# A change to a kernel

A Trainium2 kernel in raw Bass for eight cores. Each change is traced through the code before it is run; then its result is given, and at the end why.

## The inputs

From the reference program:

~~~python
kernel_name = 'mk_seq_preln_d1_jaxref_2048_707b64'
~~~

The reference program's inputs, by name, type and shape, before any split over the cores:

~~~text
L0_attn_x: float32 [4, 2048, 2048]
L0_attn_Wq: float32 [2048, 2048]
L0_attn_Wk: float32 [2048, 2048]
L0_attn_Wv: float32 [2048, 2048]
L0_attn_Wo: float32 [2048, 2048]
L0_attn_rms_w: float32 [2048]
L0_ffn_W1: float32 [8192, 2048]
L0_ffn_W2: float32 [2048, 8192]
L0_ffn_W3: float32 [8192, 2048]
~~~

## The kernel

This version passes the check below. Parts that the changes do not touch are left out, as marked.

~~~python
import itertools
import math
from contextlib import ExitStack
import numpy as np
import concourse.bass as bass
import concourse.mybir as mybir
from concourse.bass_utils import run_bass_kernel_spmd
F32 = mybir.dt.float32
BF16 = mybir.dt.bfloat16
AF = mybir.ActivationFunctionType
ALU = mybir.AluOpType
D = 2048
NH = 16
T = 1024
NTC = 8
C = 128
EPS = 1e-5
W2SCALE = 1.0 / math.sqrt(8192.0)
def _slopes():
    start = 2.0 ** (-(2.0 ** (-(math.log2(NH) - 3))))
    s = np.array([start * start ** i for i in range(NH)], dtype=np.float64)
    return np.exp(-s)
def _popcount_parity(a):
    v = a.copy()
    out = np.zeros_like(v)
# ... lines 26 to 29 left out
def rotary_tables(t0):
    freq = (1.0 / 1024.0) ** np.linspace(0.0, 1.0, 32)
    theta = np.arange(t0, t0 + T, dtype=np.float64)[:, None] * freq[None, :]
    theta = theta.reshape(NTC, C, 32).transpose(1, 0, 2).reshape(C, NTC * 32)
    return np.cos(theta).astype(np.float32), np.sin(theta).astype(np.float32)
def host_constants(core_id):
    import ml_dtypes
    r = _slopes()
    cosm, sinm = rotary_tables((core_id % 2) * T)
    cosp, sinp = rotary_tables((1 - core_id % 2) * T)
    idx = np.arange(C, dtype=np.float64)
    diff = idx[None, :] - idx[:, None]
    dmask = np.zeros((4, C, 4 * C))
    qdec = np.zeros((4, C, 4 * C))
    kd = np.zeros((C, NH))
    r128 = np.zeros((C, NH))
    for h in range(NH):
        g, cols = h // 4, slice(h % 4 * C, (h % 4 + 1) * C)
        dmask[g, :, cols] = np.where(diff >= 0, r[h] ** np.maximum(diff, 0.0), 0.0)
        qdec[g, :, cols] = (r[h] ** (idx + 1.0))[None, :]
        kd[:, h] = r[h] ** (C - 1.0 - idx)
# ... lines 51 to 61 stand in the diff
    nk, nm = K // 128, M // 128
    t = W.reshape(nk, 128, nm, 128).transpose(2, 1, 0, 3)
    return np.ascontiguousarray(t.reshape(nm, 128, nk * 128))
def tile_rhs(W):
    return np.ascontiguousarray(W.reshape(16, 128, 4, 512).transpose(2, 1, 0, 3).reshape(4, 128, 16 * 512))
def bitrev5(x):
    r = 0
    for b in range(5):
# ... lines 70 to 86 left out
def butterfly_plan():
# ... lines 88 to 92 left out
    for mi, m in enumerate(MORDER):
        level[m] = 0
        new = True
        while new:
            new = False
            for lv, bit in enumerate(LEVELS):
# ... lines 99 to 120 left out
def out_tiles():
    order = []
    for mblk in range(4):
# ... lines 124 to 132 left out
    for mblk in range(4):
        for i, (d, p) in enumerate(order[mblk]):
# ... lines 135 to 137 left out
def ahead(g, p, kind):
    if g == 0 and p < 3:
        return p + 3 * kind
    return 40 * g + 2 * p + kind
def own(g, m, kind):
    return 40 * g + 16 + 3 * m + kind
def outward(t, n):
    return 160 + 4 * t + n
# ... lines 146 to 158 left out
def turn_ahead(g, p):
    return 24 * g + p
def turn_own(g, m, q):
    return 24 * g + 8 + 2 * m + q
def build_program():
    nc = bass.Bass("TRN2", target_bir_lowering=False)
    s = Sems(nc)
    x_h = nc.dram_tensor("x", [T, D], F32, kind="ExternalInput")
    xa_h = nc.dram_tensor("xa", [T, D], F32, kind="ExternalInput")
    wq_h = nc.dram_tensor("wq_t", [4, 128, 8192], F32, kind="ExternalInput")
    wk_h = nc.dram_tensor("wk_t", [4, 128, 8192], F32, kind="ExternalInput")
    wv_h = nc.dram_tensor("wv_t", [4, 128, 8192], F32, kind="ExternalInput")
    wo_h = nc.dram_tensor("wo_t", [4, 128, 8192], F32, kind="ExternalInput")
# ... lines 172 to 188 stand in the diff
        with ExitStack() as st:
            if at:
                st.enter_context(nc.sbuf_tensor(f"under_{name}", [128, at // 2], BF16))
            return st.enter_context(nc.sbuf_tensor(name, [128, cols], dtype))
    def bank(name, cols, dtype, at):
        with ExitStack() as st:
            if at:
                st.enter_context(nc.psum_tensor(f"under_{name}", [128, at * 512], F32))
            return st.enter_context(nc.psum_tensor(name, [128, cols], dtype))
    xln = place("xln", 16 * T, BF16, 0)
    OT = place("OT", 16 * T, BF16, 32768)
    xlna = place("xlna", 16 * T, BF16, 65536)
    slotC, slotD, slotA, slotB = [place(f"slot{n}", 8192, BF16, 98304 + 16384 * i) for i, n in enumerate("CDAB")]
    slotE = place("slotE", 8192, BF16, 167936)
    WK, WV, WQ = (slotA, slotD, slotB, slotE), (slotB, slotE, slotC, slotA), (slotC, slotA, slotD, slotB)
# ... lines 204 to 210 stand in the diff
    qtok = place("qtok", 512, BF16, 190464)
    rotc = [place(f"rotc{i}", 256, F32, 191488 + 2048 * i) for i in range(2)]
    rots = [place(f"rots{i}", 256, F32, 192512 + 2048 * i) for i in range(2)]
    qkT = place("qkT", 1024, BF16, 195584)
    qdT = place("qdT", 512, BF16, 197632)
    stil = place("stil", 512, BF16, 198656)
    state = place("state", 512, F32, 199680)
    state_bf = place("state_bf", 512, BF16, 201728)
# ... lines 219 to 228 stand in the diff
    mv = [place(f"mv{i}", 2, F32, 210880 + 32 * i) for i in range(2)]
    lg = [place(f"lg{i}", 1, F32, 210944 + 32 * i) for i in range(2)]
    rstd = [place(f"rstd{i}", 1, F32, 211008 + 32 * i) for i in range(2)]
    omom = place("omom", 24 * NTC, F32, 211072)
    omv = place("omv", 2 * NTC, F32, 211840)
    oms = place("oms", NTC, F32, 211904)
    olg = place("olg", NTC, F32, 211936)
    orstd = place("orstd", NTC, F32, 211968)
    xs = [place(f"xs{i}", D, F32, at) for i, at in enumerate((167936, 131072, 139264, 147456))]
    xn2 = [place(f"xn2_{i}", D, BF16, 155648 + 4096 * i) for i in range(2)]
    hid = place("hid", 66 * T, BF16, 32768)
    wb1 = [place(f"wb1_{i}", 2048, BF16, at) for i, at in enumerate((176128, 167936))]
    wb3 = [place(f"wb3_{i}", 2048, BF16, at) for i, at in enumerate((180224, 172032))]
    gsil = [place(f"gsil{i}", T, BF16, 184320 + 2048 * i) for i in range(2)]
    htmp = [place(f"htmp{i}", T, BF16, 188416 + 2048 * i) for i in range(2)]
    w2land = [place(f"w2land{i}", 1024, F32, 192512 + 4096 * i) for i in range(4)]
    w2ring = [wb[i][:, 1024 * j: 1024 * (j + 1)] for wb, i in ((wb1, 0), (wb3, 0), (wb1, 1), (wb3, 1)) for j in range(2)]
    xpb = [t[:, :].bitcast(F32) for t in (gsil[0], gsil[1], htmp[0], htmp[1])]
# ... lines 247 to 255 stand in the diff
    def w2_tile(mblk, d, p):
        if mblk == 0 and d == 1 and p >= W2_RING:
            return xln[:, (p - W2_RING) * 512:(p - W2_RING + 1) * 512]
        return w2ring[p % W2_RING][:, d * 512:(d + 1) * 512]
    HALF = [slice(0, 512), slice(512, 1024)]
    HEAD = [slice(h * 128, (h + 1) * 128) for h in range(4)]
    def quarter(n):
        return slice(n * 512, (n + 1) * 512)
    def col(k, half):
        return slice(k * T + half * 512, k * T + (half + 1) * 512)
    def row(k):
        return slice(k * T, (k + 1) * T)
    def of_chunk(k, tc):
        return slice(k * T + tc * 128, k * T + (tc + 1) * 128)
# ... lines 270 to 276 left out
    def sync_program(e):
        def load_x(n):
            if n >= 2:
                e.wait_ge(s("ln1_normed"), n - 1)
            src = xa_h if n < 8 else x_h
            e.dma_start(out=xland[n % 2][:, :], in_=src.ap()[n % 8 * 128:(n % 8 + 1) * 128, :]
                        ).then_inc(s(f"x_landed{n % 2}"), 16)
        def load_tables(g):
            if g:
                e.wait_ge(s("masked"), 8 * g)
                e.wait_ge(s("q_decayed"), 8 * g)
                e.wait_ge(s("o_copied"), 8 * g)
# ... lines 289 to 300 stand in the diff
                e.wait_ge(s("scored"), i)
                e.wait_ge(s("q_decayed"), i)
            e.wait_ge(s("rotated"), turn_own(g, m, 0) + 1)
            e.wait_ge(s("proj_act"), SCALAR_READ[own(g, m, 0)])
            e.dma_start_transpose(out=qkT[:, 512:1024].rearrange("p (h t) -> p h t", h=4), in_=ktok[m % 2][:, :]
                                  ).then_inc(s("qk_placed"), 16)
            e.wait_ge(s("rotated"), turn_own(g, m, 1) + 1)
            e.wait_ge(s("proj_act"), SCALAR_READ[own(g, m, 2)])
            e.dma_start_transpose(out=qkT[:, 0:512].rearrange("p (h t) -> p h t", h=4), in_=qtok[:, :]
                                  ).then_inc(s("qk_placed"), 16)
        def turn_o(i):
            e.wait_ge(s("o_copied"), i + 1)
            at = i * 512
            e.dma_start_transpose(out=OT[:, at:at + 512].rearrange("p (h t) -> p h t", h=4), in_=otok[:, :]
# ... lines 315 to 347 stand in the diff
            elif gi >= 4:
                e.wait_ge(s("w2_combined"), gi - 3)
            e.dma_start(out=w2land[gi % 4][:, :], in_=w2_h.ap()[gi // 32, gi % 32]).then_inc(s(f"w2_landed{gi % 4}"), 16)
        for i in range(8):
            e.wait_ge(s(f"out_stored{i}"), 16 * 4)
    def gpsimd_program(e):
        def load_piece(src, block, c, dst, name):
            cut = slice(c * 2048, (c + 1) * 2048)
            e.dma_start(out=dst[:, cut], in_=src.ap()[block][:, cut]).then_inc(s(name), 16)
        def load_next(g, x):
            if g == 0 and 1 <= x <= 4:
                load_piece(wq_h, 0, x - 1, WQ[0], "wq_landed")
            if g and x < 4:
                if x == 0:
                    e.wait_ge(s("proj_mm"), own(g - 1, 7, 0) + 1)
                load_piece(wq_h, g, x, WQ[g], "wq_landed")
            first = 5 if g == 0 else 4
            if x == first and g:
                e.wait_ge(s("proj_mm"), own(g - 1, 7, 2) + 1)
# ... lines 367 to 374 left out
            if g == 3 and x == 8:
                e.wait_ge(s("proj_mm"), ahead(3, 7, 1) + 1)
# ... lines 377 to 380 left out
        def rotate(n, j, dst):
# ... lines 382 to 385 left out
            o = dst[:, :].rearrange("p (h s d) -> p h s d", h=4, s=2)
            e.tensor_add(o[:, :, 0, 0:32], c[:, :, 0, :], r[:, :, 1, :])
            e.tensor_sub(o[:, :, 1, 0:32], c[:, :, 1, :], r[:, :, 0, :]).then_inc(s("rotated"), 1)
        def carry(g, u):
            e.wait_ge(s("state_updated"), 15 * g + u + 1)
            if u >= 7:
                i = 8 * g + u - 7
                if i:
                    e.wait_ge(s("o_mm"), i)
                e.tensor_copy(state_bf[:, :], state[:, :]).then_inc(s("state_cast"), 1)
            if u < 14:
# ... lines 397 to 407 stand in the diff
                if p == 0 and g:
                    carry(g - 1, 14)
                load_next(g, p)
                if p >= 2:
                    e.wait_ge(s("state_mm"), 15 * g + p - 1)
                elif g and p == 1:
                    e.wait_ge(s("qk_placed"), 32 * 8 * g)
                elif g:
                    e.wait_ge(s("state_mm"), 15 * g)
                    e.wait_ge(s("qk_placed"), 32 * (8 * g - 1))
                rotate(turn_ahead(g, p), ahead(g, p, 0), ktok[p % 2])
# ... lines 419 to 421 left out
                elif p and (g or p > 2):
                    carry(g, p - 1)
            for m in range(8):
# ... lines 425 to 429 left out
                    e.wait_ge(s("qk_placed"), 32 * (8 * g + m - 1))
                rotate(turn_own(g, m, 0), own(g, m, 0), ktok[m % 2])
                if m == 0:
                    carry(g, 7)
                if 8 * g + m:
                    e.wait_ge(s("qk_placed"), 32 * (8 * g + m))
                rotate(turn_own(g, m, 1), own(g, m, 2), qtok)
# ... lines 437 to 443 stand in the diff
            else:
                e.wait_ge(s("gate_mm"), mi - 1)
            e.dma_start(out=wb1[mi % 2][:, :], in_=w1_h.ap()[MORDER[mi]]).then_inc(s(f"w1_landed{mi % 2}"), 16)
            if mi >= 2:
                e.wait_ge(s("lin_mm"), mi - 1)
            e.dma_start(out=wb3[mi % 2][:, :], in_=w3_h.ap()[MORDER[mi]]).then_inc(s(f"w3_landed{mi % 2}"), 16)
    def tensor_program(e):
        def project(j, lhs, rhs):
            if j >= 3:
                e.wait_ge(s("proj_vec"), VECTOR_READ[j - 3])
                e.wait_ge(s("proj_act"), SCALAR_READ[j - 3])
# ... lines 455 to 469 stand in the diff
                e.wait_ge(s("masked"), i)
            for h in range(4):
                mm = e.matmul(pS[:, HEAD[h]], qkT[:, (4 + h) * 128:(5 + h) * 128], qkT[:, HEAD[h]], start=True, stop=True)
            mm.then_inc(s("scored"), 1)
        def attend(i):
            g, m = i // 8, i % 8
            e.wait_ge(s("masked"), i + 1)
# ... lines 477 to 480 left out
            for h in range(4):
                e.matmul(pO[:, HEAD[h]], stil[:, HEAD[h]], vtok[m % 2][:, HEAD[h]], start=True, stop=False)
                mm = e.matmul(pO[:, HEAD[h]], qdT[:, HEAD[h]], state_bf[:, HEAD[h]], start=False, stop=True)
            mm.then_inc(s("o_mm"), 1)
        def add_to_state(g, u):
            if u < 8:
                e.wait_ge(s("rotated"), turn_ahead(g, u) + 1)
                e.wait_ge(s("proj_act"), SCALAR_READ[ahead(g, u, 0)])
                e.wait_ge(s("proj_vec"), VECTOR_READ[ahead(g, u, 1)])
            else:
                e.wait_ge(s("v_decayed"), 7 * g + u - 7)
                e.wait_ge(s("rotated"), turn_own(g, u - 8, 0) + 1)
                e.wait_ge(s("proj_act"), SCALAR_READ[own(g, u - 8, 0)])
            if 15 * g + u:
                e.wait_ge(s("state_updated"), 15 * g + u)
# ... lines 496 to 518 stand in the diff
                if g and p == 1:
# ... lines 520 to 527 stand in the diff
                if g and p == 0:
                    score(8 * g - 1)
# ... lines 530 to 542 stand in the diff
                if m >= 1:
                    attend(i - 1)
                    add_to_state(g, 8 + m - 1)
        for t in range(8):
            for n in range(4):
                if t == 0:
                    e.wait_ge(s(f"wo_landed{n}"), 64)
                if n == 0:
                    e.wait_ge(s("o_placed"), 16 * (24 + t + 1))
                project(outward(t, n), lambda h: OT[:, o_cell(h, t)], WO[n])
                if t == 0 and n == 1:
# ... lines 554 to 559 stand in the diff
                              xln[:, col(k, half)], start=(k == 0), stop=(k == 15))
            return mm
        def lin(mi, half):
            for k in range(16):
# ... lines 564 to 578 stand in the diff
            e.wait_ge(s("gated"), mi + 1)
            e.matmul(pg[mi % 2][:, HALF[0]], H128s[:, :], htmp[mi % 2][:, HALF[0]], start=True, stop=True)
            e.matmul(pg[mi % 2][:, HALF[1]], H128s[:, :], htmp[mi % 2][:, HALF[1]], start=True,
                     stop=True).then_inc(s("had_mm"), 1)
        for mi in range(1, 64):
            par = mi % 2
            e.wait_ge(s(f"w1_landed{par}"), 16 * (mi // 2 + 1))
            if mi >= 2:
                e.wait_ge(s("hid_evac"), mi - 1)
            else:
                e.wait_ge(s("proj_vec"), VECTOR_READ[outward(7, 3)])
            for k in range(16):
                for half in range(2):
                    mm = e.matmul(pg[par][:, HALF[half]], wb1[par][:, k * 128:(k + 1) * 128],
                                  xln[:, col(k, half)], start=(k == 0), stop=(k == 15))
            mm.then_inc(s("gate_mm"), 1)
            hadamard(mi - 1)
# ... lines 596 to 598 left out
            for k in range(16):
                for half in range(2):
                    mm = e.matmul(pl[par][:, HALF[half]], wb3[par][:, k * 128:(k + 1) * 128],
                                  xln[:, col(k, half)], start=(k == 0), stop=(k == 15))
            mm.then_inc(s("lin_mm"), 1)
        def out_mm(mblk, at, tc):
            d, p = OUT_TILES[mblk][at]
            hs = SLOT_OF[2 * p + d] * T + tc * 128
            return e.matmul(p8[tc][:, :], hid[:, hs:hs + 128], w2_tile(mblk, d, p), start=(at == 0), stop=(at == 63))
        def tile_ready(mblk, at):
            d, p = OUT_TILES[mblk][at]
            e.wait_ge(s("w2_combined"), 32 * mblk + p + 1)
            if mblk == 0:
                e.wait_ge(s("butterflies"), ENDED_BY[2 * p + d])
        for mblk in range(4):
            for at in range(4):
                tile_ready(mblk, at)
            for tc in ((4, 5, 0, 1, 6, 7, 2, 3) if mblk == 0 else range(8)):
                if mblk:
                    e.wait_ge(s("out_added"), (mblk - 1) * 8 + tc + 1)
                elif tc == 4:
                    e.wait_ge(s("hid_evac"), 63)
                elif tc == 0:
                    e.wait_ge(s("gated"), 63)
                elif tc == 6:
                    hadamard(63)
                elif tc == 2:
                    e.wait_ge(s("hid_evac"), 64)
                for at in range(4):
                    mm = out_mm(mblk, at, tc)
                    if tc == (3 if mblk == 0 else 7):
                        mm.then_inc(s("out_tiles"), 1)
            for at in range(4, 60):
                tile_ready(mblk, at)
                for tc in range(8):
# ... lines 634 to 637 left out
            for tc in range(8):
                for at in range(60, 64):
# ... lines 640 to 642 left out
                    elif at == 63:
                        mm.then_inc(s("out_banks"), 1)
    def scalar_program(e):
        def root(tag, n):
            e.wait_ge(s(f"{tag}_aggr"), n + 1)
            if n >= 2:
                e.wait_ge(s(f"{tag}_normed"), n - 1)
# ... lines 650 to 660 stand in the diff
        def copy_v(j, i):
            e.wait_ge(s("proj_mm"), j + 1)
            if i >= 2:
                e.wait_ge(s("o_mm"), i - 1)
            e.activation(out=vtok[i % 2][:, :], in_=pP[j % 3][:, :], func=AF.Copy).then_inc(s("proj_act"), 1)
# ... lines 666 to 702 stand in the diff
                    e.wait_ge(s("state_mm"), 15 * g + p - 1)
                elif g and p == 1:
                    e.wait_ge(s("qk_placed"), 32 * 8 * g)
                elif g:
# ... lines 707 to 718 stand in the diff
                pass_part(own(g, m, 0), ktok[m % 2])
# ... lines 720 to 743 stand in the diff
                         scale=W2SCALE).then_inc(s("hid_evac"), 1)
        for mi in range(64):
            par = mi % 2
            e.wait_ge(s("gate_mm"), mi + 1)
            if mi >= 2:
                e.wait_ge(s("gated"), mi - 1)
            e.activation(out=gsil[par][:, :], in_=pg[par][:, :], func=AF.Silu).then_inc(s("silu"), 1)
# ... lines 751 to 759 left out
        for mblk in range(4):
# ... lines 761 to 765 left out
                e.wait_ge(s("out_added"), mblk * 8 + tc + 1)
                e.dma_start(out=out_h.ap()[tc * 128:(tc + 1) * 128, quarter(mblk)], in_=xpb[tc]).then_inc(s(f"out_stored{tc}"), 16)
    def vector_program(e):
        def measure(tag, n, src, part):
            return e.bn_stats(mom[n % 2][:, 6 * part:6 * part + 6], src[:, quarter(part)])
        def gather_moments(tag, n):
            e.wait_ge(s(f"{tag}_measured"), n + 1)
# ... lines 773 to 784 stand in the diff
            e.wait_ge(s(f"x_landed{n % 2}"), 16 * (n // 2 + 1))
            for part in range(3):
                measure("ln1", n, xland[n % 2], part)
            measure("ln1", n, xland[n % 2], 3).then_inc(s("ln1_measured"), 1)
            gather_moments("ln1", n)
        def norm_x(n):
            norm("ln1", n, xn[n % 2], xland[n % 2])
        def rotary_products(n, j, cos, sin, tc):
            e.wait_ge(s("proj_mm"), j + 1)
            if n >= 2:
                e.wait_ge(s("rotated"), n - 1)
            src = rotated_part(pP[j % 3])
            for dst, tab in ((rotc[n % 2], cos), (rots[n % 2], sin)):
                mul = e.tensor_mul(dst[:, :].rearrange("p (x d) -> p x d", d=32), src,
                                   tab[:, tc * 32:(tc + 1) * 32].unsqueeze(1).broadcast_to([128, 8, 32]))
            mul.then_inc(s("proj_vec"), 1)
        def decay_v(g, x, src):
            return e.tensor_mul(vdec[x % 2][:, :].rearrange("p (h d) -> p h d", h=4), src[:, :].rearrange("p (h d) -> p h d", h=4),
                                kds[:, 4 * g:4 * g + 4].unsqueeze(2).broadcast_to([128, 4, 128]))
        def decay_v_ahead(g, p):
            j = ahead(g, p, 1)
            e.wait_ge(s("proj_mm"), j + 1)
            if p >= 2:
                e.wait_ge(s("state_mm"), 15 * g + p - 1)
            elif g:
                e.wait_ge(s("state_mm"), 15 * g)
            decay_v(g, p, pP[j % 3]).then_inc(s("proj_vec"), 1)
        def decay_v_own(g, m):
            e.wait_ge(s("proj_act"), SCALAR_READ[own(g, m, 1)])
# ... lines 814 to 831 left out
        def mask(i):
# ... lines 833 to 835 left out
            e.tensor_mul(stil[:, :], pS[:, :], dms[:, :]).then_inc(s("masked"), 1)
        def keep_o(i):
# ... lines 838 to 841 left out
            e.bn_stats(omom[:, 24 * m + 6 * g:24 * m + 6 * g + 6], pO[:, :])
            e.tensor_mul(otok[:, :], pO[:, :], rmss[:, :]).then_inc(s("o_copied"), 1)
        def mean_square_o(t):
            e.wait_ge(s("o_copied"), 24 + t + 1)
            e.bn_aggr(omv[:, 2 * t:2 * t + 2], omom[:, 24 * t:24 * t + 24]).then_inc(s("rms_aggr"), 1)
            e.wait_ge(s("rms_aggr"), t + 1)
            e.scalar_tensor_tensor(oms[:, t:t + 1], omv[:, 2 * t:2 * t + 1], omv[:, 2 * t:2 * t + 1], omv[:, 2 * t + 1:2 * t + 2],
                                   ALU.mult, ALU.add).then_inc(s("rms_mean"), 1)
        e.memset(eps_sb[:, :], EPS).then_inc(s("eps_set"), 1)
# ... lines 851 to 861 stand in the diff
        measure_x(4)
# ... lines 863 to 872 stand in the diff
                if g and p == 1:
# ... lines 874 to 890 stand in the diff
                if m >= 1:
                    decay_q(i - 1)
                if m < 7:
# ... lines 894 to 901 stand in the diff
                    update_state(g, 8 + m - 1)
                    if g == 3:
                        mean_square_o(m - 1)
        def measure_sum(t, n):
            e.wait_ge(s("proj_vec"), VECTOR_READ[outward(t, n)])
            m = measure("ln2", t, xs[t % 4], n)
            if n == 3:
                m.then_inc(s("ln2_measured"), 1)
        for t in range(8):
            for n in range(4):
                j = outward(t, n)
# ... lines 913 to 915 left out
                e.wait_ge(s("proj_mm"), j + 1)
# ... lines 917 to 925 left out
                if t and n == 0:
                    norm("ln2", t - 1, xn2[(t - 1) % 2], xs[(t - 1) % 4])
# ... lines 928 to 930 left out
            gather_moments("ln2", t)
        norm("ln2", 7, xn2[1], xs[3])
# ... lines 933 to 939 left out
        def combine(gi):
# ... lines 941 to 944 left out
            elif mblk == 0 and p < W2_RING:
                e.wait_ge(s("lin_mm"), 64)
            elif mblk == 0:
                e.wait_ge(s("out_tiles"), TILES_UPTO[0, 0, p - W2_RING])
            elif p < W2_RING:
# ... lines 950 to 956 left out
        for mi in range(64):
# ... lines 958 to 965 left out
            e.tensor_mul(htmp[par][:, :], gsil[par][:, :], pl[par][:, :]).then_inc(s("gated"), 1)
# ... lines 967 to 980 left out
        for mblk in range(4):
# ... lines 982 to 1001 left out
def host_prep(inputs):
    x = np.asarray(inputs["L0_attn_x"], dtype=np.float32)
    wq_t = tile_rhs(np.asarray(inputs["L0_attn_Wq"], dtype=np.float32))
    wk_t = tile_rhs(np.asarray(inputs["L0_attn_Wk"], dtype=np.float32))
    wv_t = tile_rhs(np.asarray(inputs["L0_attn_Wv"], dtype=np.float32))
    wo_t = tile_rhs(np.asarray(inputs["L0_attn_Wo"], dtype=np.float32))
    w1_t = tile_lhsT(np.ascontiguousarray(np.asarray(inputs["L0_ffn_W1"], dtype=np.float32).T))
    w3_t = tile_lhsT(np.ascontiguousarray(np.asarray(inputs["L0_ffn_W3"], dtype=np.float32).T))
    w2T = np.ascontiguousarray(np.asarray(inputs["L0_ffn_W2"], dtype=np.float32).T)
    w2_t = np.ascontiguousarray(w2T.reshape(32, 2, 128, 4, 512).transpose(3, 0, 2, 1, 4).reshape(4, 32, 128, 1024))
    rms_w = np.asarray(inputs["L0_attn_rms_w"], dtype=np.float32).reshape(4, 1, 512)
    rms_rows = np.ascontiguousarray(np.broadcast_to(rms_w, (4, 128, 512)))
    in_maps = []
    zeros = np.zeros((T, D), dtype=np.float32)
    for core in range(8):
        b, half = core // 2, core % 2
        m = {"x": np.ascontiguousarray(x[b, half * T:(half + 1) * T, :]),
             "xa": np.ascontiguousarray(x[b, 0:T, :]) if half == 1 else zeros,
# ... lines 1020 to 1024 left out
def kernel(**inputs):
# ... lines 1026 to 1028 left out
    out = np.empty((4, 2048, D), dtype=np.float32)
    for core in range(8):
        b, half = core // 2, core % 2
        out[b, half * T:(half + 1) * T, :] = res.results[core]["out"]
    return out
~~~

## The check

Each version is built for the chip and then run in the instruction-level simulator with its race detector on. The run must end, and the outputs must be finite and agree with the reference within bounds. A version can fail by a data race, a semaphore race, a deadlock, NaN or inf, wrong values, a read of memory that it has not written, or a refusal by the build. The simulator fills memory that was never written with NaN and refuses most reads of bytes that still belong to an earlier tile. The race detector takes semaphore waits and drains, with what follows from them, as order. Queue order serves between TensorE's matmuls and transposes, except in the row-tile case below; on another engine it does not order a compute instruction's write after an earlier compute instruction's read, whatever the distance. It also counts as data races, when nothing orders them, two engines on one PSUM bank and 32-partition quadrant, reads included; two matmuls from different row tiles of one tiling mode into one bank and quadrant; and two Pool instructions in which different Q7 cores both read or both write the same 16 partitions, the cores being counted from each operand's start partition. A wait on an engine's compute instruction covers its earlier compute instructions. Most reads of SBUF or PSUM bytes last written under another tensor's name are refused, padding included.

## Change 1, to the kernel above

~~~diff
--- before.py
+++ after.py
@@ -51,11 +51,13 @@
         r128[:, h] = r[h] ** float(C)
     i = np.arange(128)
     H128 = np.where(_popcount_parity(i[:, None] & i[None, :]) == 0, 1.0, -1.0)
+    identity = np.eye(128).astype(ml_dtypes.bfloat16).view(np.float32)
+    hadamard = H128.astype(ml_dtypes.bfloat16).view(np.float32)
     return {
-        "cosm": cosm, "sinm": sinm, "cosp": cosp, "sinp": sinp,
+        "tables": np.ascontiguousarray(np.concatenate([cosm, sinm, cosp, sinp], axis=1)),
         "dmask": dmask.astype(np.float32), "qdec": qdec.astype(np.float32),
-        "kd": kd.astype(np.float32), "r128": r128.astype(np.float32),
-        "H128": H128.astype(ml_dtypes.bfloat16), "identity": np.eye(128).astype(ml_dtypes.bfloat16),
+        "small": np.ascontiguousarray(np.concatenate(
+            [identity, hadamard, kd.astype(np.float32), r128.astype(np.float32)], axis=1)),
     }
 def tile_lhsT(W):
     K, M = W.shape
@@ -172,17 +174,11 @@
     w1_h = nc.dram_tensor("w1_t", [64, 128, 2048], F32, kind="ExternalInput")
     w3_h = nc.dram_tensor("w3_t", [64, 128, 2048], F32, kind="ExternalInput")
     w2_h = nc.dram_tensor("w2_t", [4, 32, 128, 1024], F32, kind="ExternalInput")
+    tables_h = nc.dram_tensor("tables", [128, 1024], F32, kind="ExternalInput")
+    small_h = nc.dram_tensor("small", [128, 160], F32, kind="ExternalInput")
     rmsr_h = nc.dram_tensor("rms_rows", [4, 128, 512], F32, kind="ExternalInput")
-    cosm_h = nc.dram_tensor("cosm", [128, 256], F32, kind="ExternalInput")
-    sinm_h = nc.dram_tensor("sinm", [128, 256], F32, kind="ExternalInput")
-    cosp_h = nc.dram_tensor("cosp", [128, 256], F32, kind="ExternalInput")
-    sinp_h = nc.dram_tensor("sinp", [128, 256], F32, kind="ExternalInput")
     dm_h = nc.dram_tensor("dmask", [4, 128, 512], F32, kind="ExternalInput")
     qd_h = nc.dram_tensor("qdec", [4, 128, 512], F32, kind="ExternalInput")
-    kd_h = nc.dram_tensor("kd", [128, NH], F32, kind="ExternalInput")
-    r128_h = nc.dram_tensor("r128", [128, NH], F32, kind="ExternalInput")
-    H128_h = nc.dram_tensor("H128", [128, 128], BF16, kind="ExternalInput")
-    id_h = nc.dram_tensor("identity", [128, 128], BF16, kind="ExternalInput")
     out_h = nc.dram_tensor("out", [T, D], F32, kind="ExternalOutput")
     xp_hbm = nc.dram_tensor("xp_s", [NTC, 128, D], F32, kind="Internal")
     def place(name, cols, dtype, at):
@@ -204,7 +200,8 @@
     WO = [xlna[:, 0:8192], xlna[:, 8192:16384], slotC[:, :], slotD[:, :]]
     xland = [place(f"xland{i}", D, F32, 40960 + 8192 * i) for i in range(2)]
     xn = [place(f"xn{i}", D, BF16, 57344 + 4096 * i) for i in range(2)]
-    cosm, sinm, cosp, sinp = [place(n, 256, F32, 163840 + 1024 * i) for i, n in enumerate(("cosm_s", "sinm_s", "cosp_s", "sinp_s"))]
+    tables = place("tables_s", 1024, F32, 163840)
+    cosm, sinm, cosp, sinp = [tables[:, 256 * i:256 * (i + 1)] for i in range(4)]
     ktok = [place(f"ktok{i}", 512, BF16, 184320 + 1024 * i) for i in range(2)]
     vtok = [place(f"vtok{i}", 512, BF16, 186368 + 1024 * i) for i in range(2)]
     vdec = [place(f"vdec{i}", 512, BF16, 188416 + 1024 * i) for i in range(2)]
@@ -219,10 +216,9 @@
     otok = place("otok", 512, BF16, 202752)
     dms = place("dms", 512, F32, 203776)
     qds = place("qds", 512, F32, 205824)
-    idents = place("idents", 128, BF16, 209920)
-    H128s = place("H128s", 128, BF16, 210176)
-    kds = place("kds", NH, F32, 210432)
-    r128s = place("r128s", NH, F32, 210496)
+    small = place("small_s", 160, F32, 209920)
+    idents, H128s = small[:, 0:64].bitcast(BF16), small[:, 64:128].bitcast(BF16)
+    kds, r128s = small[:, 128:144], small[:, 144:160]
     rmss = place("rmss", 512, F32, 207872)
     eps_sb = place("eps_sb", 1, F32, 210624)
     mom = [place(f"mom{i}", 24, F32, 210688 + 96 * i) for i in range(2)]
@@ -247,9 +243,9 @@
     xpb += [xln[:, (24 + 2 * i) * 512:(26 + 2 * i) * 512].bitcast(F32) for i in range(4)]
     pP = [bank(f"pP{i}", 512, F32, i) for i in range(3)]
     pA = bank("pA", 512, F32, 3)
-    pX = [bank(f"pX{i}", 1024, BF16, 4 + 3 * i) for i in range(2)]
     pS = bank("pS", 512, F32, 5)
     pO = bank("pO", 512, F32, 6)
+    pX = [bank(f"pX{i}", 1024, BF16, 4 + 3 * i) for i in range(2)]
     pg = [bank("pg0", T, F32, 4), bank("pg1", T, F32, 2)]
     pl = [bank("pl0", T, F32, 0), bank("pl1", T, F32, 6)]
     p8 = [bank(f"p8_{i}", 512, F32, i) for i in range(8)]
@@ -289,12 +285,6 @@
             e.dma_start(out=dms[:, :], in_=dm_h.ap()[g]).then_inc(s("masks_landed"), 16)
             e.dma_start(out=qds[:, :], in_=qd_h.ap()[g]).then_inc(s("masks_landed"), 16)
             e.dma_start(out=rmss[:, :], in_=rmsr_h.ap()[g]).then_inc(s("masks_landed"), 16)
-        def turn_normed(tag, n, dst, tc, src):
-            e.wait_ge(s(f"{tag}_normed"), n + 1)
-            e.dma_start_transpose(out=dst[:, :].rearrange("p (k t) -> p k t", t=T)[:, :, tc * 128:(tc + 1) * 128],
-                                  in_=src[:, :]).then_inc(s(f"{tag}_placed{n % 2}"), 16)
-        def turn_x(n):
-            turn_normed("ln1", n, xln, n % 8, xn[n % 2])
         def turn_qk(i):
             g, m = i // 8, i % 8
             if i:
@@ -315,33 +305,22 @@
                                   ).then_inc(s("o_placed"), 16)
         for n in range(10):
             load_x(n)
-            if n == 6:
+            if n == 7:
                 load_tables(0)
-        for n in range(8, 11):
-            turn_x(n)
-            load_x(n + 2)
         for g in range(4):
-            for p in range(3):
-                if g and p == 0:
-                    turn_qk(8 * g - 1)
-                    turn_o(8 * g - 2)
-                if g and p == 2:
-                    turn_o(8 * g - 1)
-                    load_tables(g)
+            if g:
+                turn_qk(8 * g - 1)
+                turn_o(8 * g - 2)
+                turn_o(8 * g - 1)
+                load_tables(g)
             for m in range(8):
                 if m >= 1:
                     turn_qk(8 * g + m - 1)
                 if m >= 2:
                     turn_o(8 * g + m - 2)
-                if g == 0 and m < 5:
-                    turn_x(11 + m)
-                if g == 0 and m < 3:
-                    load_x(13 + m)
         turn_qk(31)
         turn_o(30)
         turn_o(31)
-        for t in range(8):
-            turn_normed("ln2", t, xln, t, xn2[t % 2])
         for gi in range(128):
             if gi == 0:
                 e.wait_ge(s("gate_mm"), 1)
@@ -397,11 +376,12 @@
                 e.tensor_mul(state[:, :].rearrange("p (h d) -> p h d", h=4), state[:, :].rearrange("p (h d) -> p h d", h=4),
                              r128s[:, 4 * g:4 * g + 4].unsqueeze(2).broadcast_to([128, 4, 128])
                              ).then_inc(s("state_decayed"), 1)
+        e.wait_ge(s("small_landed"), 16)
+        e.wait_ge(s("tables_landed"), 16)
         for c in range(4):
             load_piece(wk_h, 0, c, WK[0], "wk_landed")
         for c in range(4):
             load_piece(wv_h, 0, c, WV[0], "wv_landed")
-        e.wait_ge(s("consts_landed"), 16 * 8)
         for g in range(4):
             for p in range(8):
                 x = 16 * g + p
@@ -437,7 +417,7 @@
         carry(3, 14)
         for mi in range(64):
             if mi == 0:
-                e.wait_ge(s("proj_mm"), own(3, 7, 0) + 1)
+                e.wait_ge(s("proj_mm"), outward(3, 3) + 1)
             elif mi == 1:
                 e.wait_ge(s("xp_stored0"), 16 * 2)
                 e.wait_ge(s("ln2_normed"), 5)
@@ -455,15 +435,15 @@
             for k in range(16):
                 mm = e.matmul(pP[j % 3][:, :], lhs(k), rhs[:, quarter(k)], start=(k == 0), stop=(k == 15))
             mm.then_inc(s("proj_mm"), 1)
-        def turn_rows(n):
-            e.wait_ge(s("ln1_normed"), n + 1)
+        def turn_normed(tag, n, src):
+            e.wait_ge(s(f"{tag}_normed"), n + 1)
             for half in range(2):
                 if n:
-                    e.wait_ge(s("xa_placed"), 2 * n - 1 + half)
+                    e.wait_ge(s(f"{tag}_placed"), 2 * n - 1 + half)
                 for k in range(8):
-                    t = e.transpose(pX[half][:, k * 128:(k + 1) * 128], xn[n % 2][:, (8 * half + k) * 128:(8 * half + k + 1) * 128],
+                    t = e.transpose(pX[half][:, k * 128:(k + 1) * 128], src[:, (8 * half + k) * 128:(8 * half + k + 1) * 128],
                                     idents[:, :])
-                t.then_inc(s("xa_turned"), 1)
+                t.then_inc(s(f"{tag}_turned"), 1)
         def score(i):
             e.wait_ge(s("qk_placed"), 32 * (i + 1))
             if i:
@@ -496,23 +476,26 @@
             for h in range(4):
                 mm = e.matmul(pA[:, HEAD[h]], ktok[u % 2][:, HEAD[h]], vdec[u % 2][:, HEAD[h]], start=True, stop=True)
             mm.then_inc(s("state_mm"), 1)
-        e.wait_ge(s("consts_landed"), 16 * 8)
+        e.wait_ge(s("small_landed"), 16)
+        turn_normed("ln1", 0, xn[0])
+        turn_normed("ln1", 1, xn[1])
         e.wait_ge(s("wk_landed"), 64)
         for p in range(3):
-            turn_rows(p)
-            e.wait_ge(s("xa_placed"), 2 * (p + 1))
+            e.wait_ge(s("ln1_placed"), 2 * (p + 1))
             project(ahead(0, p, 0), lambda k: xlna[:, of_chunk(k, p)], WK[0])
+            if p == 0:
+                turn_normed("ln1", 2, xn[0])
         e.wait_ge(s("wv_landed"), 64)
         for p in range(3):
             project(ahead(0, p, 1), lambda k: xlna[:, of_chunk(k, p)], WV[0])
             if p == 0:
-                turn_rows(3)
+                turn_normed("ln1", 3, xn[1])
             else:
                 add_to_state(0, p - 1)
         for g in range(4):
             for p in range(0 if g else 3, 8):
                 if g == 0:
-                    e.wait_ge(s("xa_placed"), 2 * (p + 1))
+                    e.wait_ge(s("ln1_placed"), 2 * (p + 1))
                 if p == 0:
                     e.wait_ge(s("wk_landed"), 64 * (g + 1))
                 project(ahead(g, p, 0), lambda k: xlna[:, of_chunk(k, p)], WK[g])
@@ -520,8 +503,8 @@
                     attend(8 * g - 1)
                 if p:
                     add_to_state(g, p - 1)
-                if g == 0 and p < 7:
-                    turn_rows(p + 1)
+                if g == 0:
+                    turn_normed("ln1", p + 1, xn[(p + 1) % 2])
                 if p == 0:
                     e.wait_ge(s("wv_landed"), 64 * (g + 1))
                 project(ahead(g, p, 1), lambda k: xlna[:, of_chunk(k, p)], WV[g])
@@ -530,13 +513,15 @@
             for m in range(8):
                 i = 8 * g + m
                 if g == 0:
-                    e.wait_ge(s(f"ln1_placed{m % 2}"), 16 * (m // 2 + 1))
+                    e.wait_ge(s("ln1_placed"), 2 * (8 + m + 1))
                 project(own(g, m, 0), lambda k: xln[:, of_chunk(k, m)], WK[g])
                 if m == 0:
                     add_to_state(g, 7)
                 project(own(g, m, 1), lambda k: xln[:, of_chunk(k, m)], WV[g])
                 if m >= 1:
                     score(i - 1)
+                if g == 0 and m < 7:
+                    turn_normed("ln1", 9 + m, xn[(9 + m) % 2])
                 if m == 0:
                     e.wait_ge(s("wq_landed"), 64 * (g + 1))
                 project(own(g, m, 2), lambda k: xln[:, of_chunk(k, m)], WQ[g])
@@ -554,6 +539,8 @@
                     score(31)
                 if t == 0 and n == 2:
                     attend(31)
+                if t and n == 2:
+                    turn_normed("ln2", t - 1, xn2[(t - 1) % 2])
         def gate(mi, half):
             for k in range(16):
                 mm = e.matmul(pg[mi % 2][:, HALF[half]], wb1[mi % 2][:, k * 128:(k + 1) * 128],
@@ -564,15 +551,14 @@
                 mm = e.matmul(pl[mi % 2][:, HALF[half]], wb3[mi % 2][:, k * 128:(k + 1) * 128],
                               xln[:, col(k, half)], start=(k == 0), stop=(k == 15))
             return mm
-        e.wait_ge(s("ln2_placed0"), 32)
-        e.wait_ge(s("ln2_placed1"), 32)
+        e.wait_ge(s("ln2_placed"), 8)
         e.wait_ge(s("w1_landed0"), 16)
         gate(0, 0)
         e.wait_ge(s("w3_landed0"), 16)
         e.wait_ge(s("proj_vec"), VECTOR_READ[outward(7, 2)])
         lin(0, 0)
-        e.wait_ge(s("ln2_placed0"), 64)
-        e.wait_ge(s("ln2_placed1"), 64)
+        turn_normed("ln2", 7, xn2[1])
+        e.wait_ge(s("ln2_placed"), 16)
         gate(0, 1).then_inc(s("gate_mm"), 1)
         lin(0, 1).then_inc(s("lin_mm"), 1)
         def hadamard(mi):
@@ -650,11 +636,12 @@
             e.activation(out=lg[n % 2][:, :], in_=mv[n % 2][:, 1:2], func=AF.Ln, bias=eps_sb[:, :]).then_inc(s(f"{tag}_log"), 1)
             e.wait_ge(s(f"{tag}_log"), n + 1)
             e.activation(out=rstd[n % 2][:, :], in_=lg[n % 2][:, :], func=AF.Exp, scale=-0.5).then_inc(s(f"{tag}_rstd"), 1)
-        def place_rows(n):
+        def place_normed(tag, n, dst, tc):
             for half in range(2):
-                e.wait_ge(s("xa_turned"), 2 * n + half + 1)
-                e.activation(out=xlna[:, :].rearrange("p (k t) -> p k t", t=T)[:, 8 * half:8 * half + 8, n * 128:(n + 1) * 128],
-                             in_=pX[half][:, :].rearrange("p (k t) -> p k t", t=128), func=AF.Copy).then_inc(s("xa_placed"), 1)
+                e.wait_ge(s(f"{tag}_turned"), 2 * n + half + 1)
+                e.activation(out=dst[:, :].rearrange("p (k t) -> p k t", t=T)[:, 8 * half:8 * half + 8, tc * 128:(tc + 1) * 128],
+                             in_=pX[half][:, :].rearrange("p (k t) -> p k t", t=128), func=AF.Copy
+                             ).then_inc(s(f"{tag}_placed"), 1)
         def pass_part(j, dst):
             e.wait_ge(s("proj_vec"), VECTOR_READ[j])
             e.activation(out=passed_part(dst), in_=passed_part(pP[j % 3]), func=AF.Copy).then_inc(s("proj_act"), 1)
@@ -666,37 +653,37 @@
         def load_x_again(t):
             if t == 0:
                 e.wait_ge(s("proj_mm"), own(3, 7, 0) + 1)
-            elif t < 3:
-                e.wait_ge(s("proj_mm"), own(3, 7, 1) + 1)
-            elif t == 3:
+            elif t < 4:
                 e.wait_ge(s("proj_mm"), own(3, 7, 2) + 1)
             else:
                 e.wait_ge(s(f"xp_stored{t % 4}"), 16 * (t // 4))
                 e.wait_ge(s("ln2_normed"), t - 3)
             e.dma_start(out=xs[t % 4][:, :], in_=x_h.ap()[t * 128:(t + 1) * 128, :]).then_inc(s(f"x_again{t % 4}"), 16)
+        def load_x(n):
+            e.wait_ge(s("ln1_normed"), n - 1)
+            e.dma_start(out=xland[n % 2][:, :], in_=x_h.ap()[(n - 8) * 128:(n - 7) * 128, :]
+                        ).then_inc(s(f"x_landed{n % 2}"), 16)
         def rms_root(t):
             e.wait_ge(s("rms_mean"), t + 1)
             e.activation(out=olg[:, t:t + 1], in_=oms[:, t:t + 1], func=AF.Ln, bias=eps_sb[:, :]).then_inc(s("rms_log"), 1)
             e.wait_ge(s("rms_log"), t + 1)
             e.activation(out=orstd[:, t:t + 1], in_=olg[:, t:t + 1], func=AF.Exp, scale=-0.5).then_inc(s("rms_rstd"), 1)
-        for dst, src in ((idents, id_h), (cosp, cosp_h), (sinp, sinp_h), (kds, kd_h), (r128s, r128_h),
-                         (cosm, cosm_h), (sinm, sinm_h), (H128s, H128_h)):
-            e.dma_start(out=dst[:, :], in_=src.ap()).then_inc(s("consts_landed"), 16)
+        e.dma_start(out=small[:, :], in_=small_h.ap()).then_inc(s("small_landed"), 16)
+        e.dma_start(out=tables[:, :], in_=tables_h.ap()).then_inc(s("tables_landed"), 16)
         e.wait_ge(s("eps_set"), 1)
         root("ln1", 0)
         root("ln1", 1)
-        place_rows(0)
+        place_normed("ln1", 0, xlna, 0)
+        place_normed("ln1", 1, xlna, 1)
         root("ln1", 2)
         pass_part(ahead(0, 0, 0), ktok[0])
-        place_rows(1)
+        place_normed("ln1", 2, xlna, 2)
         pass_part(ahead(0, 1, 0), ktok[1])
-        place_rows(2)
         root("ln1", 3)
-        place_rows(3)
+        place_normed("ln1", 3, xlna, 3)
         e.wait_ge(s("state_mm"), 1)
         pass_part(ahead(0, 2, 0), ktok[0])
         root("ln1", 4)
-        root("ln1", 5)
         for g in range(4):
             for p in range(0 if g else 3, 8):
                 if p >= 2:
@@ -707,12 +694,15 @@
                     e.wait_ge(s("state_mm"), 15 * g)
                     e.wait_ge(s("qk_placed"), 32 * (8 * g - 1))
                 pass_part(ahead(g, p, 0), ktok[p % 2])
-                if g == 0 and p < 7:
-                    place_rows(p + 1)
+                if g == 0 and p == 7:
+                    load_x(10)
                 if g == 0:
-                    root("ln1", p + 3)
+                    place_normed("ln1", p + 1, xlna if p < 7 else xln, (p + 1) % 8)
+                    root("ln1", p + 2)
             for m in range(8):
                 i = 8 * g + m
+                if g == 0 and m < 5:
+                    load_x(11 + m)
                 e.wait_ge(s("state_mm"), 15 * g + 8 + m - 1)
                 if m >= 2:
                     e.wait_ge(s("qk_placed"), 32 * (i - 1))
@@ -720,24 +710,23 @@
                 if g == 3 and m == 7:
                     load_x_again(0)
                 copy_v(own(g, m, 1), i)
-                if g == 0 and m < 5:
-                    root("ln1", 11 + m)
-                if g == 3 and m == 7:
-                    load_x_again(1)
-                    load_x_again(2)
+                if g == 0 and m < 6:
+                    root("ln1", 10 + m)
+                if g == 0 and m < 7:
+                    place_normed("ln1", 9 + m, xln, 1 + m)
                 if i:
                     e.wait_ge(s("qk_placed"), 32 * i)
                 pass_part(own(g, m, 2), qtok)
                 if g == 3 and m:
                     rms_root(m - 1)
-        load_x_again(3)
         rms_root(7)
         for t in range(8):
+            if t < 7:
+                load_x_again(t + 1)
             e.wait_ge(s("proj_vec"), VECTOR_READ[outward(t, 3)])
             e.dma_start(out=xp_hbm.ap()[t], in_=xs[t % 4][:, :]).then_inc(s(f"xp_stored{t % 4}"), 16)
-            if 1 <= t <= 4:
-                load_x_again(t + 3)
             root("ln2", t)
+            place_normed("ln2", t, xln, t)
         def keep_hidden(mi):
             e.wait_ge(s("had_mm"), mi + 1)
             e.activation(out=hid[:, row(MORDER[mi])], in_=pg[mi % 2][:, :], func=AF.Copy,
@@ -773,12 +762,8 @@
             e.bn_aggr(mv[n % 2][:, :], mom[n % 2][:, :]).then_inc(s(f"{tag}_aggr"), 1)
         def norm(tag, n, dst, src):
             e.wait_ge(s(f"{tag}_rstd"), n + 1)
-            if tag == "ln1" and 2 <= n < 10:
-                e.wait_ge(s("xa_turned"), 2 * n - 2)
-            elif tag == "ln1" and n >= 10:
-                e.wait_ge(s(f"ln1_placed{n % 2}"), 16 * (n // 2 - 4))
-            elif n >= 2:
-                e.wait_ge(s(f"ln2_placed{n % 2}"), 16 * (n // 2))
+            if n >= 2:
+                e.wait_ge(s(f"{tag}_turned"), 2 * n - 2)
             e.tensor_scalar(dst[:, :], src[:, :], mv[n % 2][:, 0:1], rstd[n % 2][:, :], ALU.subtract, ALU.mult
                             ).then_inc(s(f"{tag}_normed"), 1)
         def measure_x(n):
@@ -851,11 +836,13 @@
         for n in range(3):
             measure_x(n)
             norm_x(n)
-        e.wait_ge(s("consts_landed"), 16 * 8)
-        for p in range(3):
-            rotary_products(turn_ahead(0, p), ahead(0, p, 0), cosp, sinp, p)
+        e.wait_ge(s("small_landed"), 16)
+        e.wait_ge(s("tables_landed"), 16)
+        rotary_products(turn_ahead(0, 0), ahead(0, 0, 0), cosp, sinp, 0)
+        rotary_products(turn_ahead(0, 1), ahead(0, 1, 0), cosp, sinp, 1)
         measure_x(3)
         norm_x(3)
+        rotary_products(turn_ahead(0, 2), ahead(0, 2, 0), cosp, sinp, 2)
         decay_v_ahead(0, 0)
         decay_v_ahead(0, 1)
         update_state(0, 0)
@@ -863,10 +850,10 @@
         norm_x(4)
         decay_v_ahead(0, 2)
         update_state(0, 1)
-        measure_x(5)
-        norm_x(5)
         for g in range(4):
             for p in range(0 if g else 3, 8):
+                if g == 0:
+                    measure_x(p + 2)
                 rotary_products(turn_ahead(g, p), ahead(g, p, 0), cosp, sinp, p)
                 if g and p == 0:
                     decay_q(8 * g - 1)
@@ -874,17 +861,15 @@
                     keep_o(8 * g - 1)
                 if p:
                     update_state(g, p - 1)
-                if g == 0:
-                    measure_x(p + 3)
                 decay_v_ahead(g, p)
                 if g and p == 0:
                     mask(8 * g - 1)
                 if g == 0:
-                    norm_x(p + 3)
+                    norm_x(p + 2)
             for m in range(8):
                 i = 8 * g + m
-                if g == 0 and m < 5:
-                    measure_x(11 + m)
+                if g == 0 and m < 6:
+                    measure_x(10 + m)
                 rotary_products(turn_own(g, m, 0), own(g, m, 0), cosm, sinm, m)
                 if m == 0:
                     update_state(g, 7)
@@ -894,8 +879,8 @@
                     decay_v_own(g, m)
                 if m >= 1:
                     mask(i - 1)
-                if g == 0 and m < 5:
-                    norm_x(11 + m)
+                if g == 0 and m < 6:
+                    norm_x(10 + m)
                 rotary_products(turn_own(g, m, 1), own(g, m, 2), cosm, sinm, m)
                 if m >= 1:
                     keep_o(i - 1)
~~~

### Trace

1. The hunks, in order.
- Host: eight constants become `tables` [128,1024] and `small` [128,160], bf16 pairs viewed as F32.
- DRAM handles follow; `tables_s` sits at 163840, `small_s` at 209920, with slices and bitcasts in place of the old tensors.
- `pX` is declared after `pO`; banks stay 4 and 7.
- Sync loses all ln1/ln2 DMA transposes and `load_x(10..15)`.
- GpSimd waits on `small_landed`/`tables_landed`; the first w1 load waits on `outward(3, 3)`.
- Tensor: `turn_normed` for ln1 (16 chunks) and ln2 (8), through pX.
- Scalar: `place_normed`, `load_x` and new places for `load_x_again` and `root`.
- Vector: `norm` waits on `{tag}_turned`; measures are reordered.

2. Constants. `tables` is 1024·4 = 4096 bytes, 163840 to 167936, exactly up to slotE. `small` is 640 bytes, 209920 to 210560, below `eps_sb` at 210624 and above the end of `rmss` at 209920. F32 columns 0:64 bitcast to 128 bf16, matching `identity`; 64:128 is H128; then kd and r128. Tensor waits for `small_landed` 16; GpSimd and Vector wait for both before the loops that read them. Each semaphore has one DMA and is awaited at the full 16. The `in_maps` lines are left out. Closed as far as printed.

3. Does ln1 start up? Scalar runs root 0, root 1, place 0, place 1, root 2. Tensor turns 0 and 1; turn 1 waits placed 1 and 2, which place 0 gives. Vector norm 2 waits `ln1_turned` >= 2, so xn[0] is free. Tensor p=0 waits placed 2, projects, turns 2 (placed 3, 4 from place 1). Scalar's pass_part 0 needs Vector's rotary 0, which follows norm 2 and project 0. Place 2 gives placed 6 for p=2. Scalar's root 3 follows pass_part 1, matching Vector's measure 3 after rotary 1; norm 3 waits turned 4. Turn 3 follows the first V projection, which needs only j=0 read. Pass_part 2 waits state_mm 1, issued before the p=2 V projection. No cycle.

4. Middle and last ln1 trips. At g=0, p=3: Vector measures 5; Scalar passes, places 4, roots 5; Tensor turns 4 between K and V; norm 5 waits turned 8 (turn 3). At p=7: measure 9, load_x(10) waits normed 9 (norm 8, from p=6), turn 8 goes to xln chunk 0. At m=0: Tensor waits placed 18, turn 9 needs norm 9 from p=7, norm 10 waits turned 18. `load_x(11)` waits normed 10. At m=4 `load_x(15)` waits normed 14, i.e. norm 13 at m=3. At m=5 norm 15; at m=6 turn 15; at m=7 placed 32. All counts are reached.

5. Could ln1's pX meet another bank user? During attention pP holds banks 0 to 2, pA 3, pS 5, pO 6, and pX 4 and 7. Each turn waits for the previous place of the same half: `2 * n - 1 + half` is 1 and 2 for n=1, 3 and 4 for n=2. That closes pX reuse inside one tag. ln2's n=0 has no wait, but Tensor passed placed 32 at m=7, so ln1's last pX reads are over.

6. ln2 supply. Scalar t=0 issues load_x_again(1), stores, roots 0, then place 0 blocks for turn 0 at outward t=1, n=2. Vector at t=1 has its x, and norms 0 after its n=0 sum. At t=6, load_x_again(7) precedes place 6, so Vector's t=7 does not wait for place 6. xs[1..3] lie in slotA and slotB, and their first load waits for `own(3, 7, 2)`, after the last V and Q reads. No deadlock.

7. ln2 and the FFN banks: what still uses pX when FFN begins? `pg = [bank("pg0", T, F32, 4), ...]`: pg0 is 1024 F32, banks 4 and 5, and HALF[0] is bank 4. pX[0] is bank 4 as well. The first FFN work is
`e.wait_ge(s("ln2_placed"), 8)`, `w1_landed0`, then `gate(0, 0)`, which writes bank 4. Placed 8 covers chunks 0 to 3 only.
Is the read of pX[0] for chunk 6 ordered before that write? Turn 6 is issued at t=7, n=2; its waits are placed 11 and 12, so places 0 to 5 are done. Place 6's first half is the 13th increment, and Scalar can start it only after turn 6's first half.

8. Every possible order between that read and `gate(0, 0)`. After turn 6 Tensor runs project outward(7,3), waiting for the reads of j-3 = outward(7,0): Vector's read of (7,0) precedes norm 6 and cannot follow place 6. Scalar has no outward read in the printed lines. `w1_landed0` depends on `outward(3, 3) + 1`. The wait for `VECTOR_READ[outward(7, 2)]` stands after `gate(0, 0)`, as does `w3_landed0`. The next pX-related wait, placed 13 in turn 7, also stands after the gate. Hence Scalar's `in_=pX[0]` read of chunk 6 and Tensor's write of bank 4 over all partitions have nothing between them. In time the read will often finish during outward(7,3), but semaphores do not state that. The Trainium skill's PSUM page says that two engines on one bank and quadrant at once raise a collision, and that the guard should be by bank.

9. A second fault at the same place. After `gate(0, 0)` and `lin(0, 0)` comes `turn_normed("ln2", 7, xn2[1])`, whose half 0 writes all 2 KiB of bank 4 as pX[0]. The gate's result for tokens 0 to 511 is lost. `gate(0, 1)` fills only bank 5, then increments `gate_mm`, and Scalar's Silu reads `pg[par][:, :]`, banks 4 and 5. It would find bank 4 last written under pX0: a refused read, or wrong numbers without that rule. This is certain, but later than step 8.

10. Remaining spots. pX[1], bank 7, is not written by gate or lin of mi=0 (`pl0` is banks 0 and 1). Turn 7 half 1 waits placed 14, and placed 16 is awaited before `gate(0, 1)`, so later bank 7 use by pl1 is safe. xn2 reuse follows `ln2_turned`. These close.

11. Weighing. Up to the last output projection the moved transposes hold together. The unordered pair in step 8 comes first: Scalar reads pX[0] for chunk 6 while `gate(0, 0)` may write bank 4, and a detector working from semaphore order sees it on every schedule. The overwritten bank in step 9 would give a refused read at the first Silu if the race were not reported first. Forecast: a data race on PSUM bank 4, with the refused read as runner-up.

Verdict before the run: it fails with a data race (chance of passing: 3 in 100).

### Result

The version failed with a data race.

~~~text
PsumBankConflict: PSUM bank conflict (core 0): PE WRITE(pg0) and the earlier Activation READ(pX0) both use PSUM bank 4, partitions 0-31, and nothing orders them: the earlier instruction is Activation instruction #258 and engine PE is only synchronized with Activation instructions through #257.
Prior Instruction I-12670 : ACT Activation out=[dt.bfloat16@xln_set+768:[[16384, 128], [1024, 8], [1, 128]]] in=[dt.bfloat16@pX0_set:[[1024, 128], [1, 1024]], 0, 1, 0] func=ActivationFunctionType.Copy  update:S[ln2_placed]++1
Current Instruction I-5025 :  PE Matmult out=[dt.float32@pg0_set:[[1024, 128], [1, 512]]] in=[dt.bfloat16@xln_set:[[16384, 128], [1, 512]], dt.bfloat16@wb1_0_set:[[2048, 128], [1, 128]]] start_tensor_calc=True stop_tensor_calc=False tile_size=(128, 128) tile_position=(0, 0) 
~~~

## Trying a fix

Steps 7 to 9 found this. PE writes `pg0` in bank 4 while Activation #258 reads `pX0`; its output `xln_set+768` is token 768, chunk 6, and PE is synchronized only through #257. A repair must also keep turn 7 from overwriting `gate(0, 0)`. Moving that gate after `ln2_placed` 16 does both.

~~~diff
--- before.py
+++ after.py
@@ -553,6 +553,4 @@
             return mm
         e.wait_ge(s("ln2_placed"), 8)
-        e.wait_ge(s("w1_landed0"), 16)
-        gate(0, 0)
         e.wait_ge(s("w3_landed0"), 16)
         e.wait_ge(s("proj_vec"), VECTOR_READ[outward(7, 2)])
@@ -560,4 +558,6 @@
         turn_normed("ln2", 7, xn2[1])
         e.wait_ge(s("ln2_placed"), 16)
+        e.wait_ge(s("w1_landed0"), 16)
+        gate(0, 0)
         gate(0, 1).then_inc(s("gate_mm"), 1)
         lin(0, 1).then_inc(s("lin_mm"), 1)
~~~

Count 16 covers every Scalar read of both `pX` banks, and no transpose follows, so `pg0` keeps both gate halves. `lin(0, 0)` stays early: it writes bank 0, whose last Vector read, of `outward(7, 1)`, is covered by the wait for `outward(7, 2)`. The w3 load waits for nothing the gate gives, so no cycle arises, and no count changes. The remaining risk is a fault in the feed-forward part, hidden until now, around memory reused in left-out lines. Chance of passing: 87 in 100.

The patched version passed the check.

The run confirms the reordered feed-forward start in the simulator; the patched version was not run on a chip. The patch cures both the race and the overwriting of the first gate half, and keeps the ln2 transposes on Tensor. It gives up the overlap of `gate(0, 0)` with the last chunks. Giving `pg0` banks that `pX` does not use would be another place to mend, and the earlier reads of those banks would then have to be awaited before the gate. That `VECTOR_READ[outward(7, 2)]` covers the read of `outward(7, 1)` rests on a left-out table.

## Why change 1 failed

The deciding rule is the check's: two engines on one PSUM bank and 32-partition quadrant need an order between them, reads included. The Trainium skill's PSUM page says that such an overlap raises a collision and can give wrong data, so on a chip the result can be wrong. Before the change, ln2 went by `e.dma_start_transpose` and left PSUM alone.

The trace in hindsight. Steps 7 and 8 decided it, naming the pair, the bank and chunk 6 as the message does. The message also supports step 8 on other orderings: no unprinted table entry ordered the copy. Steps 2 and 8 touch left-out lines, `in_maps` and the `SCALAR_READ` and `VECTOR_READ` tables. Step 9's second fault is sound by the code, but no run showed it or how it would be reported. The patched version lacks it, as `gate(0, 0)` now comes after the last transpose.

To carry over. When transposes move from DMA into PSUM and run up to the next phase, list which bank each later tile shares with them. Then check that every earlier copy-out from the shared bank is ordered before that tile's first write, by the semaphore count awaited there or by another chain of waits, and that no transpose into the bank is issued between that write and the tile's last read.
